# A change to a kernel

A Trainium2 kernel in raw Bass. Each change is traced through the code before it is run; then its result is given, and at the end why.

## The inputs

From the reference program:

~~~python
kernel_name = 'mk_seq_preln_d1_jaxref_r4_521079'
_drawn_inputs = setup_inputs
def setup_inputs(seed: int=0):
    np.random.seed(seed)
    _w = jnp.asarray
    def _L0_attn_setup():
        import jax, jax.numpy as jnp
        import numpy as np
        import math
        HIDDEN = 256
        HEADS = 16
        HEAD_DIM = HIDDEN // HEADS
        MAX_POS = 512
        BATCH = 2
        SEQ = 512
        key = jax.random.key(seed)
        ks = jax.random.split(key, 8)
        s = 0.02
        return {'hidden_states': jax.random.normal(ks[0], (BATCH, SEQ, HIDDEN), jnp.float32), 'Wq': jax.random.normal(ks[1], (HIDDEN, HIDDEN), jnp.float32) * s, 'bq': jnp.zeros((HIDDEN,), jnp.float32), 'Wk': jax.random.normal(ks[2], (HIDDEN, HIDDEN), jnp.float32) * s, 'bk': jnp.zeros((HIDDEN,), jnp.float32), 'Wv': jax.random.normal(ks[3], (HIDDEN, HIDDEN), jnp.float32) * s, 'bv': jnp.zeros((HIDDEN,), jnp.float32), 'dist_emb': jax.random.normal(ks[4], (2 * MAX_POS - 1, HEAD_DIM), jnp.float32) * s}
    _L0_attn_in = _L0_attn_setup()
    def _L0_ffn_setup():
        import jax, jax.numpy as jnp
        import numpy as np
        TOP_K = 2
        key = jax.random.key(seed)
        ks = jax.random.split(key, 7)
        B, L, D, H, E, S = (2, 512, 256, 128, 16, 512)
        s = lambda fan_in: (1.0 / np.sqrt(fan_in)).astype(np.float32)
        return {'x': jax.random.normal(ks[0], (B, L, D), jnp.float32), 'gate_w': jax.random.normal(ks[1], (E, D), jnp.float32) * s(D), 'w1': jax.random.normal(ks[2], (E, H, D), jnp.float32) * s(D), 'w2': jax.random.normal(ks[3], (E, D, H), jnp.float32) * s(H), 'sfc1': jax.random.normal(ks[4], (S, D), jnp.float32) * s(D), 'sfc2': jax.random.normal(ks[5], (S, D), jnp.float32) * s(D), 'sfc3': jax.random.normal(ks[6], (D, S), jnp.float32) * s(S)}
    _L0_ffn_in = _L0_ffn_setup()
    _d = {'L0_attn_hidden_states': _L0_attn_in['hidden_states'], 'L0_attn_Wq': _L0_attn_in['Wq'], 'L0_attn_bq': _L0_attn_in['bq'], 'L0_attn_Wk': _L0_attn_in['Wk'], 'L0_attn_bk': _L0_attn_in['bk'], 'L0_attn_Wv': _L0_attn_in['Wv'], 'L0_attn_bv': _L0_attn_in['bv'], 'L0_attn_dist_emb': _L0_attn_in['dist_emb'], 'L0_ffn_gate_w': _L0_ffn_in['gate_w'], 'L0_ffn_w1': _L0_ffn_in['w1'], 'L0_ffn_w2': _L0_ffn_in['w2'], 'L0_ffn_sfc1': _L0_ffn_in['sfc1'], 'L0_ffn_sfc2': _L0_ffn_in['sfc2'], 'L0_ffn_sfc3': _L0_ffn_in['sfc3']}
    _x0 = _d['L0_attn_hidden_states']
    _d['L0_attn_hidden_states'] = jax.random.normal(jax.random.fold_in(jax.random.key(seed), 1), (8, 1024, 256), dtype=_x0.dtype)
    del _x0
    return _d
def setup_inputs(seed=0):
    import zlib
    import numpy as np
    out = dict(_drawn_inputs(seed))
    spreads = {'L0_attn_bq': (0.0, 0.8), 'L0_attn_bk': (0.0, 0.8), 'L0_attn_bv': (0.0, 0.1)}
    factors = {'L0_attn_Wq': 3.877, 'L0_attn_Wk': 3.768, 'L0_attn_dist_emb': 8.0}
    for name, (base, spread) in spreads.items():
        noise = np.random.default_rng([zlib.crc32(name.encode()), seed]).standard_normal(out[name].shape)
        drawn = base * np.exp(spread * noise) if base else spread * noise
        out[name] = jnp.asarray(drawn.astype(out[name].dtype))
    for name, factor in factors.items():
        out[name] = (out[name] * factor).astype(out[name].dtype)
    return out
~~~

## The kernel

This version passes the check below. Parts that the changes do not touch are left out, as marked.

~~~python
from contextlib import ExitStack
import numpy as np
import concourse.bass as bass
from concourse import mybir
from concourse.alu_op_type import AluOpType as ALU
FP32 = mybir.dt.float32
BF16 = mybir.dt.bfloat16
U32 = mybir.dt.uint32
ACT = mybir.ActivationFunctionType
AXIS = mybir.AxisListType
P = 128
B, S, D = 8, 1024, 256
H, DH = 16, 16
BH = B * H
HG = H // 2
E, F = 16, 128
SH = 512
MAX_POS = 512
TABLE = 2 * S
EPS = 1e-5
DC = D // P
TOK = 512
TT = TOK // P
GROUPS = B * S // TOK
KT = S // P
PART_A = (0, 0, 0, 1, 1, 2)
PART_B = (0, 1, 2, 0, 1, 0)
ROWS = len(PART_A) * DH
HQ = 64
HK = HQ
ZQ = 256
WIN = HQ + P - 1
def wait_count(engine, semaphore, count):
    if not (isinstance(count, int) and count <= 0):
        engine.wait_ge(semaphore, count)
def wait_apart(engine, semaphore, count, passed):
    wait_count(engine, semaphore, count)
    if not isinstance(count, int):
        engine.sem_inc(passed, 1)
def all_groups(engine, group):
    group(0, 0, True)
    with engine.Fori(0, GROUPS // 2 - 1) as i:
        group(i * 2 + 1, 1, True)
        group(i * 2 + 2, 0, True)
    group(GROUPS - 1, 1, False)
def tokens_of(tensor, g):
    return tensor.rearrange("b (c t p) d -> (b c) p t d", c=S // TOK, p=P)[bass.ds(g, 1)].rearrange("o p t d -> (o p) t d")
def _bank_pair(ctx, nc, name):
    return ctx.enter_context(nc.psum_tensor(name, [P, 2, 512], FP32))
def project(nc, io, scratch):
    WIDE = 2 * DH * TABLE // P
    with ExitStack() as ctx:
        def sb(name, shape, dt=FP32):
            return ctx.enter_context(nc.sbuf_tensor(name, shape, dt))
        def sem(name):
            return ctx.enter_context(nc.semaphore(name))
# ... lines 57 to 75 left out
        psT = ctx.enter_context(nc.psum_tensor("p_psT", [P, DC, TOK], FP32))
        psQK = ctx.enter_context(nc.psum_tensor("psQK", [P, 4, TOK], FP32))
        psV = ctx.enter_context(nc.psum_tensor("psV", [P, TT, D], FP32))
# ... lines 79 to 88 left out
        STORES = 3 * 6 + 1
        with nc.Block() as block:
            @block.sync
            def _(sp):
                def load_x(g, par):
                    sp.dma_start(x_sb[:, par], tokens_of(io["x"], g)).then_inc(x_in[par], 16)
                def group(g, par, more):
                    if more:
                        sp.wait_ge(xn_ready, g + 1)
                        load_x((g + 2) % GROUPS, par)
                    for part, ready in enumerate((part1, part2, part3)):
                        sp.wait_ge(ready, g + 1)
                        for rows, first in (("q_rows", 0), ("k_rows", 2)):
                            dst = scratch[rows][part, bass.ds(g // 2 * 2, 2), :, :, par * TOK:(par + 1) * TOK]
                            sp.dma_start(dst.rearrange("g d h s -> (d h) g s"),
                                         parts[:, par, part, first:first + 2, :]).then_inc(stored[par], 16)
                        for tiles, first in (("q_tiles", 0), ("k_tiles", 2)):
                            for half in range(2):
                                dst = scratch[tiles][part, par * TOK // HK:(par + 1) * TOK // HK, bass.ds(g // 2 * 2 + half, 1)]
                                sp.dma_start(dst.rearrange("t g d h s -> (d h) (t g) s"),
                                             parts[:, par, part, first + half, :].rearrange("p (t s) -> p t s", s=HK)
                                             ).then_inc(stored[par], 16)
                    sp.wait_ge(v_ready, g + 1)
                    sp.dma_start(scratch["v"][bass.ds(g // 2, 1), :, par * TT:(par + 1) * TT, :].rearrange("o p t n -> p (o t) n"),
                                 v_sb[:, par]).then_inc(stored[par], 16)
                load_x(0, 0)
                sp.dma_start(ident[:, :], io["ident"]).then_inc(weights_in, 16)
                for w, name in ((wq, "wq_t"), (wk, "wk_t"), (wv, "wv_t")):
                    sp.dma_start(w[:, :, :], io[name].rearrange("(c p) n -> p c n", p=P)).then_inc(weights_in, 16)
                for bias, name in ((bias_q, "bq"), (bias_k, "bk")):
                    with nc.allow_non_contiguous_dma(reason="256 biases, once"):
                        sp.dma_start(bias[:, :], io[name].rearrange("(c p) -> p c", p=P)).then_inc(weights_in, 16)
                sp.dma_start(bias_v[:, :], io["bv"].rearrange("(a n) -> a n", a=1).to_broadcast([P, D])).then_inc(weights_in, 16)
                load_x(1, 1)
                low = S - MAX_POS
                n = 2 * MAX_POS - 1
                sp.dma_start(table[:, 1, 0:low], io["dist_t"][:, n - low:n]).then_inc(table_in, 16)
                sp.dma_start(table[:, 1, low:low + n], io["dist_t"]).then_inc(table_in, 16)
                sp.dma_start(table[:, 0, S - MAX_POS:S - MAX_POS + n], io["dist_rev"]).then_inc(table_in, 16)
                sp.dma_start(table[:, 0, S - MAX_POS + n:S - MAX_POS + n + low], io["dist_rev"][:, 0:low]).then_inc(table_in, 16)
                sp.wait_ge(table_filled, 3)
                for way in range(2):
                    sp.dma_start(wide[way * P // 2:(way + 1) * P // 2, :], table[:, way, :]).then_inc(wide_in, 16)
                sp.wait_ge(part_cut, 3)
                for g, part in enumerate(PART_B):
                    for way in range(2):
                        sp.dma_start(scratch["tables"][way, g * DH:(g + 1) * DH, :].rearrange("d (c j) -> (d c) j", j=WIDE),
                                     wide_parts[way * P // 2:(way + 1) * P // 2, part, :]).then_inc(tables_out, 16)
                all_groups(sp, group)
                sp.wait_ge(x_in[0], (GROUPS // 2 + 1) * 16)
                for par in range(2):
                    sp.wait_ge(stored[par], B * STORES * 16)
                sp.wait_ge(tables_out, 16 * 2 * len(PART_B))
            @block.gpsimd
            def _(pool):
                nc.gpsimd.memset(minus_half[:, :], -0.5).then_inc(consts_set, 1)
                pool.wait_ge(consts_set, 1)
                def group(g, par, more):
                    pool.wait_ge(var_ready, g + 1)
                    nc.gpsimd.tensor_tensor(rstd[:, par], var_eps[:, par], minus_half[:, :], ALU.pow).then_inc(rstd_ready, 1)
                all_groups(pool, group)
            @block.vector
            def _(dve):
                def normalise(g, par):
                    dve.wait_ge(x_in[par], (g // 2) * 16 + 16)
                    for t in range(TT):
                        nc.vector.bn_stats(stats[:, par, t], x_sb[:, par, t]).then_inc(stat_step, 1)
                    for t in range(TT):
                        wait_apart(dve, stat_step, g * 2 * TT + t + 1, dve_passed)
                        nc.vector.bn_aggr(moments[:, par, t], stats[:, par, t]).then_inc(stat_step, 1)
                    dve.wait_ge(stat_step, g * 2 * TT + 2 * TT)
                    nc.vector.tensor_scalar(var_eps[:, par], moments[:, par, :, 1], EPS, None, ALU.add).then_inc(var_ready, 1)
                    dve.wait_ge(rstd_ready, g + 1)
                    wait_count(dve, xT_psum, g - 1)
                    for t in range(TT):
                        ins = nc.vector.tensor_scalar(xn[:, par, t], x_sb[:, par, t], moments[:, par, t, 0:1],
                                                      rstd[:, par, t:t + 1], ALU.subtract, ALU.mult)
                    ins.then_inc(xn_ready, 1)
                def cut_tables():
                    dve.wait_ge(table_in, 64)
                    n = 2 * MAX_POS - 1
                    end = S - MAX_POS + n
                    nc.vector.tensor_copy(table[:, 1, end:TABLE], table[:, 1, end - 1:end].to_broadcast([DH, TABLE - end])
                                          ).then_inc(table_filled, 1)
                    first = S - MAX_POS
                    nc.vector.tensor_copy(table[:, 0, 0:first], table[:, 0, first:first + 1].to_broadcast([DH, first])
                                          ).then_inc(table_filled, 1)
                    nc.vector.memset(table[:, 0, TABLE - 1:TABLE], 0.0).then_inc(table_filled, 1)
                    dve.wait_ge(wide_in, 32)
                    for way, factor in ((0, -1.0), (1, 4.0)):
                        rows = wide[way * P // 2:(way + 1) * P // 2, :]
                        nc.vector.tensor_scalar(rows, rows, factor, None, ALU.mult).then_inc(table_step, 1)
                    for part in range(3):
                        dve.wait_ge(table_step, 2 + part)
                        nc.vector.tensor_copy(wide_parts[:, part], wide[:, :]).then_inc(part_cut, 1)
                        if part < 2:
                            dve.wait_ge(part_cut, part + 1)
                            nc.vector.tensor_tensor(wide[:, :], wide[:, :], wide_parts[:, part], ALU.subtract).then_inc(table_step, 1)
                def group(g, par, more):
                    if more:
                        normalise(g + 1, 1 - par)
                    dve.wait_ge(part1, g + 1)
                    wait_count(dve, part3, g)
                    nc.vector.tensor_tensor(rest[:, :], qk32[:, :], parts[:, par, 0].rearrange("p a t -> p (a t)"),
                                            ALU.subtract).then_inc(rest1, 1)
                    dve.wait_ge(v_psum, g + 1)
                    wait_count(dve, stored[par], g // 2 * STORES * 16)
                    nc.vector.tensor_tensor(v_sb[:, par], psV[:, :, :], bias_v[:, None, :].to_broadcast([P, TT, D]),
                                            ALU.add).then_inc(v_ready, 1)
                    dve.wait_ge(part2, g + 1)
                    nc.vector.tensor_tensor(parts[:, par, 2].rearrange("p a t -> p (a t)"), rest[:, :],
                                            parts[:, par, 1].rearrange("p a t -> p (a t)"), ALU.subtract).then_inc(part3, 1)
                normalise(0, 0)
                dve.wait_ge(weights_in, 7 * 16)
                nc.vector.tensor_scalar(bias_k4[:, :], bias_k[:, :], -0.25, None, ALU.mult).then_inc(bias_set, 1)
                cut_tables()
                all_groups(dve, group)
            @block.tensor
            def _(pe):
                def transpose_x(g, par):
                    pe.wait_ge(xn_ready, g + 1)
                    for c in range(DC):
                        for t in range(TT):
                            ins = nc.tensor.transpose(psT[:, c, t * P:(t + 1) * P], xn[:, par, t, c * P:(c + 1) * P], ident[:, :])
                    ins.then_inc(xT_psum, 1)
                def group(g, par, more):
                    pe.wait_ge(xT_ready, g + 1)
                    wait_count(pe, qk32_ready, g * 4)
                    for slot in range(4):
                        w, half = (wq, wk)[slot // 2], slot % 2
                        for c in range(DC):
                            ins = nc.tensor.matmul(psQK[:, slot, :], w[:, c, half * P:(half + 1) * P], xT[:, par, c, :],
                                                   start=c == 0, stop=c == DC - 1)
                        ins.then_inc(qk_psum, 1)
                    if more:
                        transpose_x(g + 1, 1 - par)
                    wait_count(pe, v_ready, g)
                    for t in range(TT):
                        for c in range(DC):
                            ins = nc.tensor.matmul(psV[:, t, :], xT[:, par, c, t * P:(t + 1) * P], wv[:, c, :],
                                                   start=c == 0, stop=c == DC - 1)
                    ins.then_inc(v_psum, 1)
                pe.wait_ge(weights_in, 7 * 16)
                transpose_x(0, 0)
                all_groups(pe, group)
            @block.scalar
            def _(act):
                def copy_x(g, par):
                    act.wait_ge(xT_psum, g + 1)
                    nc.scalar.activation(xT[:, par], psT[:, :, :], ACT.Copy).then_inc(xT_ready, 1)
                def group(g, par, more):
                    wait_count(act, rest1, g)
                    for slot in range(4):
                        bias, scale = ((bias_q, 1.0), (bias_k4, -0.25))[slot // 2]
                        act.wait_ge(qk_psum, g * 4 + slot + 1)
                        nc.scalar.activation(qk32[:, slot * TOK:(slot + 1) * TOK], psQK[:, slot, :], ACT.Identity,
                                             bias=bias[:, slot % 2:slot % 2 + 1], scale=scale).then_inc(qk32_ready, 1)
                    if more:
                        copy_x(g + 1, 1 - par)
                    act.wait_ge(qk32_ready, g * 4 + 4)
                    wait_count(act, stored[par], g // 2 * STORES * 16)
                    nc.scalar.activation(parts[:, par, 0].rearrange("p a t -> p (a t)"), qk32[:, :], ACT.Copy).then_inc(part1, 1)
                    act.wait_ge(rest1, g + 1)
                    nc.scalar.activation(parts[:, par, 1].rearrange("p a t -> p (a t)"), rest[:, :], ACT.Copy).then_inc(part2, 1)
                act.wait_ge(weights_in, 7 * 16)
                act.wait_ge(bias_set, 1)
                copy_x(0, 0)
                all_groups(act, group)
def position(nc, scratch):
    PER_BLOCK = 4
    QQ = S // (HQ * PER_BLOCK)
    BLOCKS = QQ * KT
    STEPS = 8
    LEAD = 4
    ORDER = [("query", 0), ("query", 1)] + [("key", step) for step in range(LEAD)]
    for step in range(2, STEPS):
        ORDER += [("query", step)] + [("key", step + LEAD - 2)] * (step + LEAD - 2 < STEPS)
    QS, KS = HQ // STEPS, P // STEPS
    PARTS = 8
    PQ = HQ // PARTS
    GROUPS6 = len(PART_A)
    with ExitStack() as ctx:
        def sb(name, shape, dt=FP32):
            return ctx.enter_context(nc.sbuf_tensor(name, shape, dt))
        def sem(name):
            return ctx.enter_context(nc.semaphore(name))
        queries = [sb(f"queries{h}", [ROWS, BH, HQ], BF16) for h in range(PER_BLOCK)]
        keys = sb("keys", [ROWS, 2, BH, HK], BF16)
        falling = [sb(f"falling{i}", [ROWS, WIN], BF16) for i in range(2)]
        rising = [sb(f"rising{i}", [ROWS, WIN], BF16) for i in range(2)]
        z = [sb(f"z{i}", [P, HQ, P]) for i in range(2)]
        q_ps = [_bank_pair(ctx, nc, f"q_ps{i}") for i in range(2)]
        k_ps = [_bank_pair(ctx, nc, f"k_ps{i}") for i in range(2)]
        keys_in = [sem(f"keys_in{half}") for half in range(2)]
        queries_in = [sem(f"queries_in{h}") for h in range(PER_BLOCK)]
        falling_in = [sem(f"falling_in{i}") for i in range(2)]
        rising_in = [sem(f"rising_in{i}") for i in range(2)]
        z_out = [[sem(f"z_out{i}_{part}") for part in range(PARTS)] for i in range(2)]
        pe_passed, sp_passed = sem("z_pe_passed"), sem("z_sp_passed")
        q_terms, q_copied, k_terms, k_added = sem("q_terms"), sem("q_copied"), sem("k_terms"), sem("k_added")
        with nc.Block() as block:
            @block.sync
            def _(sp):
                def load_queries(qq, h):
                    for g in range(GROUPS6):
                        sp.dma_start(queries[h][g * DH:(g + 1) * DH, :, :].rearrange("d (g h) s -> d g (h s)", h=HG),
                                     scratch["q_tiles"][PART_A[g], qq * PER_BLOCK + h].rearrange("g d h s -> d g (h s)")
                                     ).then_inc(queries_in[h], 16)
                def load_keys(kt, half):
                    for g in range(GROUPS6):
                        sp.dma_start(keys[g * DH:(g + 1) * DH, half].rearrange("d (g h) s -> d g (h s)", h=HG),
                                     scratch["k_tiles"][PART_A[g], bass.ds(kt * 2 + half, 1)].rearrange("o g d h s -> d (o g) (h s)")
                                     ).then_inc(keys_in[half], 16)
                def load_falling(qq, kt, h):
                    sp.dma_start(falling[h % 2][:, :], scratch["tables"][0, :, bass.ds(kt * P + (S - HQ - (qq * PER_BLOCK + h) * HQ), WIN)]
                                 ).then_inc(falling_in[h % 2], 16)
                def load_rising(qq, kt, h):
                    sp.dma_start(rising[h % 2][:, :], scratch["tables"][1, :, bass.ds((S - P + (qq * PER_BLOCK + h) * HQ) - kt * P, WIN)]
                                 ).then_inc(rising_in[h % 2], 16)
                def block_of(qq, kt, nxt, last=False):
                    for h in range(PER_BLOCK):
                        m = (kt + qq * KT) * PER_BLOCK + h
                        if h == PER_BLOCK - 1 and not last:
                            for half in range(2):
                                wait_apart(sp, k_terms, m * STEPS + (half + 1) * STEPS // 2, sp_passed)
                                load_keys(nxt[1], half)
                        wait_apart(sp, k_added, (m + 1) * STEPS, sp_passed)
                        for part in range(PARTS):
                            first = qq * PER_BLOCK * HQ + h * HQ + part * PQ
                            sp.dma_start(scratch["z"][first // ZQ][:, first % ZQ:first % ZQ + PQ, bass.ds(kt * P, P)],
                                         z[h % 2][:, part * PQ:(part + 1) * PQ, :]).then_inc(z_out[h % 2][part], 16)
                        load_rising(*((qq, kt) if h < 2 else nxt), (h + 2) % PER_BLOCK)
                        wait_apart(sp, q_terms, (m + 2) * STEPS, sp_passed)
                        load_falling(*((qq, kt) if h < 1 else nxt), (h + 3) % PER_BLOCK)
                        if nxt[0] == qq + 1:
                            for j in ((0, 1), (2,), (3,), ())[h]:
                                load_queries(qq + 1, j)
                for h in range(2):
                    load_queries(0, h)
                    load_falling(0, 0, h)
                    load_rising(0, 0, h)
                for half in range(2):
                    load_keys(0, half)
                for h in range(2, PER_BLOCK):
                    load_queries(0, h)
                sp.wait_ge(q_terms, STEPS)
                load_falling(0, 0, 2)
                for qq in range(QQ):
                    with sp.Fori(0, KT - 1) as kt:
                        block_of(qq, kt, (qq, kt + 1))
                    block_of(qq, KT - 1, (qq + 1, 0) if qq < QQ - 1 else (0, 0), last=qq == QQ - 1)
                for i in range(2):
                    for part in range(PARTS):
                        sp.wait_ge(z_out[i][part], BLOCKS * PER_BLOCK // 2 * 16)
                    sp.wait_ge(falling_in[i], (BLOCKS * PER_BLOCK // 2 + 2 - i) * 16)
                    sp.wait_ge(rising_in[i], (BLOCKS * PER_BLOCK // 2 + 1) * 16)
            @block.tensor
            def _(pe):
                def query_terms(m, h, step):
                    wait_count(pe, q_copied, m * STEPS + step - 1)
                    for i in range(QS):
                        q = step * QS + i
                        ins = nc.tensor.matmul(q_ps[step % 2][:, i // 4, (i % 4) * P:(i % 4 + 1) * P], queries[h][:, :, q],
                                               falling[h % 2][:, HQ - 1 - q:HQ - 1 - q + P], start=True, stop=True)
                    ins.then_inc(q_terms, 1)
                def key_terms(m, h, step):
                    pe.wait_ge(k_added, m * STEPS + max(step - 1, 0))
                    for i in range(KS):
                        k = step * KS + i
                        ins = nc.tensor.matmul(k_ps[step % 2][:, i // 8, (i % 8) * HQ:(i % 8 + 1) * HQ], keys[:, k // HK, :, k % HK],
                                               rising[h % 2][:, P - 1 - k:P - 1 - k + HQ], start=True, stop=True)
                    ins.then_inc(k_terms, 1)
                pe.wait_ge(queries_in[0], GROUPS6 * 16)
                pe.wait_ge(falling_in[0], 16)
                for step in range(STEPS):
                    query_terms(0, 0, step)
                with pe.Fori(0, BLOCKS) as n:
                    for h in range(PER_BLOCK):
                        m = n * PER_BLOCK + h
                        pe.wait_ge(rising_in[h % 2], (n * 2 + h // 2 + 1) * 16)
                        pe.wait_ge(falling_in[(h + 1) % 2], (n * 2 + (h + 1) // 2 + 1) * 16)
                        quarter = n // KT if h < PER_BLOCK - 1 else ((n + 1) % BLOCKS) // KT
                        pe.wait_ge(queries_in[(h + 1) % PER_BLOCK], (quarter + 1) * GROUPS6 * 16)
                        for kind, step in ORDER:
                            if kind == "query":
                                query_terms(m + 1, (h + 1) % PER_BLOCK, step)
                            else:
                                if h == 0 and step % (STEPS // 2) == 0:
                                    pe.wait_ge(keys_in[step // (STEPS // 2)], (n + 1) * GROUPS6 * 16)
                                key_terms(m, h, step)
            @block.scalar
            def _(act):
                def copy(m, h, step):
                    act.wait_ge(q_terms, m * STEPS + step + 1)
                    nc.scalar.activation(z[h % 2][:, step * QS:(step + 1) * QS, :],
                                         q_ps[step % 2][:, :, :].rearrange("p a (q k) -> p (a q) k", k=P), ACT.Copy).then_inc(q_copied, 1)
                for step in range(STEPS):
                    copy(0, 0, step)
                with act.Fori(0, BLOCKS) as n:
                    for h in range(PER_BLOCK):
                        for step in range(STEPS):
                            if step % (STEPS // PARTS) == 0:
                                act.wait_ge(z_out[(h + 1) % 2][step // (STEPS // PARTS)], (n * 2 + (h + 1) // 2) * 16)
                            copy(n * PER_BLOCK + h + 1, (h + 1) % PER_BLOCK, step)
            @block.vector
            def _(dve):
                with dve.Fori(0, BLOCKS) as n:
                    for h in range(PER_BLOCK):
                        m = n * PER_BLOCK + h
                        dve.wait_ge(q_copied, (m + 1) * STEPS)
                        for step in range(STEPS):
                            dve.wait_ge(k_terms, m * STEPS + step + 1)
                            part = z[h % 2][:, :, step * KS:(step + 1) * KS].rearrange("p q k -> p k q")
                            nc.vector.tensor_tensor(part, k_ps[step % 2][:, :, :].rearrange("p a (k q) -> p (a k) q", q=HQ),
                                                    part, ALU.add).then_inc(k_added, 1)
def attend(nc, io, scratch, ctx_all):
    GT = 4
    VW = 32
    HALF = KT // 2
    ZSLOTS = 4
    ROW_DMAS = len(PART_A) + len(PART_B)
    with ExitStack() as ctx:
        def sb(name, shape, dt=FP32):
            return ctx.enter_context(nc.sbuf_tensor(name, shape, dt))
        def sem(name):
            return ctx.enter_context(nc.semaphore(name))
        ident = sb("a_ident", [P, P])
        q_rows = [sb(f"q_rows{i}", [ROWS, S], BF16) for i in range(2)]
        k_rows = [sb(f"k_rows{i}", [ROWS, S], BF16) for i in range(2)]
        z = [sb(f"a_z{i}", [P, S]) for i in range(ZSLOTS)]
        scores = [sb(f"scores{i}", [P, S]) for i in range(GT)]
        minus_max = sb("minus_max", [P, GT])
        probs = [sb(f"probs{i}", [P, S]) for i in range(2)]
        probs_t = [sb(f"probs_t{i}", [P, KT, GT * P]) for i in range(2)]
        v_batch = sb("v_batch", [P, 2, KT, H, DH])
        v_head = [sb(f"v_head{i}", [P, KT, VW]) for i in range(2)]
        pv_sb = sb("pv_sb", [P, P])
        inv_sum = sb("inv_sum", [P, GT])
        qk_ps = [_bank_pair(ctx, nc, f"qk_ps{i}") for i in range(2)]
        pt_ps = [ctx.enter_context(nc.psum_tensor(f"pt_ps{i}", [P, HALF, P], FP32)) for i in range(2)]
        pv_ps = ctx.enter_context(nc.psum_tensor("pv_ps", [P, 512], FP32))
        back_ps = ctx.enter_context(nc.psum_tensor("back_ps", [P, 512], FP32))
        ident_in, v_in, v_head_ready, v_head_set = sem("ident_in"), sem("v_in"), sem("v_head_ready"), sem("v_head_set")
        rows_in = [sem(f"rows_in{i}") for i in range(2)]
        z_in = [sem(f"z_in{i}") for i in range(ZSLOTS)]
        dve_passed, pool_passed = sem("a_dve_passed"), sem("a_pool_passed")
        qk_done, scores_ready, exp_done = sem("qk_done"), sem("scores_ready"), sem("exp_done")
        transposed = [sem(f"transposed{i}") for i in range(2)]
        copied = [sem(f"copied{i}") for i in range(2)]
        pv_done, pv_copied, back_done, inv_ready, ctx_written = (
            sem(n) for n in ("pv_done", "pv_copied", "back_done", "inv_ready", "ctx_written"))
        with nc.Block() as block:
            @block.sync
            def _(sp):
                def load_rows(h, slot, batch):
                    rows, name, pattern = ((q_rows, "q_rows", PART_A), (k_rows, "k_rows", PART_B))[batch // 2]
                    for g in range(batch % 2 * 3, batch % 2 * 3 + 3):
                        sp.dma_start(rows[slot][g * DH:(g + 1) * DH, :],
                                     scratch[name][pattern[g], bass.ds(h // HG, 1), :, bass.ds(h % HG, 1), :].rearrange("g d h s -> (g d) (h s)")
                                     ).then_inc(rows_in[slot], 16)
                def load_z(h, t):
                    sp.dma_start(z[t % ZSLOTS][:, :], scratch["z"][t * P // ZQ][bass.ds(h, 1), t * P % ZQ:t * P % ZQ + P, :].rearrange(
                        "o q k -> (o q) k")).then_inc(z_in[t % ZSLOTS], 16)
                def head(h, slot, last=False):
                    if not last:
                        wait_count(sp, qk_done, h * KT)
                    for t in range(KT):
                        if not last and t < 4:
                            load_rows(h + 1, 1 - slot, t)
                        if not (last and t >= KT - ZSLOTS):
                            sp.wait_ge(scores_ready, h * KT + t + 1)
                            load_z(h + (t + ZSLOTS) // KT, (t + ZSLOTS) % KT)
                sp.dma_start(ident[:, :], io["ident"]).then_inc(ident_in, 16)
                for t in range(ZSLOTS):
                    load_rows(0, 0, t)
                    load_z(0, t)
                head(0, 0)
                with sp.Fori(0, BH // 2 - 1) as i:
                    head(i * 2 + 1, 1)
                    head(i * 2 + 2, 0)
                head(BH - 1, 1, last=True)
            @block.gpsimd
            def _(pool):
                def load_v(b):
                    pool.dma_start(v_batch[:, bass.ds(b % 2, 1)].rearrange("p o t h d -> p (o t) (h d)"),
                                   scratch["v"][bass.ds(b % B, 1)].rearrange("o p t n -> (o p) t n")).then_inc(v_in, 16)
                def head_v(b, h):
                    for slot in range(2):
                        n = b * H + h
                        wait_apart(pool, pv_done, n * 2 - 1 + slot, pool_passed)
                        nc.gpsimd.tensor_copy(v_head[slot][:, :, 0:DH],
                                              v_batch[:, bass.ds(b % 2, 1), :, bass.ds(h, 1), :].rearrange("p o t i d -> p (o t i) d")
                                              ).then_inc(v_head_ready, 1)
                for slot in range(2):
                    nc.gpsimd.memset(v_head[slot][:, :, :], 0.0).then_inc(v_head_set, 1)
                pool.wait_ge(v_head_set, 2)
                for slot in range(2):
                    nc.gpsimd.memset(v_head[slot][:, :, DH:DH + 1], 1.0).then_inc(v_head_set, 1)
                pool.wait_ge(v_head_set, 4)
                load_v(0)
                pool.wait_ge(v_in, 16)
                head_v(0, 0)
                with pool.Fori(1, H) as h:
                    head_v(0, h)
                with pool.Fori(1, B) as b:
                    load_v(b)
                    wait_apart(pool, v_in, b * 16 + 16, pool_passed)
                    with pool.Fori(0, H) as h:
                        head_v(b, h)
            @block.tensor
            def _(pe):
                def scores_of(h, t, slot):
                    n = h * KT + t
                    if t == 0:
                        pe.wait_ge(rows_in[slot], (h // 2 + 1) * ROW_DMAS * 16)
                    if isinstance(n, int) and n in (2, 3):
                        pe.wait_ge(scores_ready, n - 1)
                    for c in range(S // 512):
                        ins = nc.tensor.matmul(qk_ps[t % 2][:, c, :], q_rows[slot][:, t * P:(t + 1) * P],
                                               k_rows[slot][:, c * 512:(c + 1) * 512], start=True, stop=True)
                    ins.then_inc(qk_done, 1)
                def transpose_probs(h, t, back=None):
                    n = h * KT + t
                    if isinstance(n, int) and n == 0:
                        pe.wait_ge(exp_done, 1)
                    for half in range(2):
# ... lines 515 to 517 left out
                    for half in range(2):
                        for k in range(HALF):
                            kt = half * HALF + k
                            ins = nc.tensor.transpose(pt_ps[half][:, k, :], probs[t % 2][:, kt * P:(kt + 1) * P], ident[:, :])
                        ins.then_inc(transposed[half], 1)
                def products(g, slot, part):
                    if part == 0:
                        wait_count(pe, pv_copied, g)
                        pe.wait_ge(v_head_ready, g + 1)
                    for kt in range(part * 2, part * 2 + 2):
                        for j in range(GT):
                            ins = nc.tensor.matmul(pv_ps[j * VW:(j + 1) * VW, 0:P], v_head[slot][:, kt, :],
                                                   probs_t[slot][:, kt, j * P:(j + 1) * P], start=kt == 0, stop=kt == KT - 1)
                    if part == GT - 1:
                        ins.then_inc(pv_done, 1)
                def transpose_back(g):
                    nc.tensor.transpose(back_ps[:, 0:P], pv_sb[:, :], ident[:, :]).then_inc(back_done, 1)
                def head(h, slot, first=False, last=False):
                    for t in range(KT):
                        g = h * 2 + t // GT
                        if t < KT - 2:
                            scores_of(h, t + 2, slot)
                        elif not last:
                            scores_of(h + 1, t + 2 - KT, 1 - slot)
                        if t % GT == 0 and not first:
                            products(g - 2, t // GT, GT - 1)
                        elif t % GT > 0 and not (first and t < GT):
                            products(g - 1, 1 - t // GT, t % GT - 1)
                        transpose_probs(h, t, back=g - 2 if t % GT == 2 and not first else None)
                pe.wait_ge(ident_in, 16)
                scores_of(0, 0, 0)
                scores_of(0, 1, 0)
                head(0, 0, first=True)
                with pe.Fori(0, BH // 2 - 1) as i:
                    head(i * 2 + 1, 1)
                    head(i * 2 + 2, 0)
                head(BH - 1, 1, last=True)
                groups = BH * 2
                products(groups - 2, 0, GT - 1)
# ... lines 557 to 567 left out
            def _(act):
                def exponentials(h, t):
                    n = h * KT + t
                    act.wait_ge(scores_ready, n + 1)
                    nc.scalar.activation(probs[t % 2][:, :], scores[t % GT][:, :], ACT.Exp, scale=-1.0,
                                         bias=minus_max[:, t % GT:t % GT + 1]).then_inc(exp_done, 1)
                def copy_half(h, t):
                    n, g = h * KT + t, h * 2 + t // GT
                    act.wait_ge(transposed[1], n + 1)
                    nc.scalar.activation(probs_t[t // GT][:, HALF:KT, (t % GT) * P:(t % GT + 1) * P], pt_ps[1][:, :, :],
                                         ACT.Copy).then_inc(copied[1], 1)
                def copy_products(g):
                    act.wait_ge(pv_done, g + 1)
                    nc.scalar.activation(pv_sb[:, :], pv_ps[:, 0:P], ACT.Copy).then_inc(pv_copied, 1)
                def head(h, first=False):
                    for t in range(KT):
                        exponentials(h, t)
                        if t > 0:
                            copy_half(h, t - 1)
                        elif not first:
                            copy_half(h - 1, KT - 1)
                        if t % GT == 0 and not first:
                            copy_products(h * 2 + t // GT - 2)
                head(0, first=True)
                with act.Fori(0, BH // 2 - 1) as i:
                    head(i * 2 + 1)
                    head(i * 2 + 2)
                head(BH - 1)
                groups = BH * 2
                copy_half(BH - 1, KT - 1)
                copy_products(groups - 2)
                copy_products(groups - 1)
            @block.vector
            def _(dve):
                def add_positions(h, t):
                    n = h * KT + t
                    dve.wait_ge(z_in[t % ZSLOTS], (h * 2 + t // ZSLOTS + 1) * 16)
                    wait_apart(dve, qk_done, n + 1, dve_passed)
                    nc.vector.tensor_tensor_reduce(
                        out=scores[t % GT][:, :], in0=qk_ps[t % 2][:, :, :].rearrange("p a k -> p (a k)"), in1=z[t % ZSLOTS][:, :],
                        scale=1.0, scalar=3.0e38, op0=ALU.add, op1=ALU.min,
                        accum_out=minus_max[:, t % GT:t % GT + 1]).then_inc(scores_ready, 1)
                def copy_half(h, t):
                    n, g = h * KT + t, h * 2 + t // GT
                    dve.wait_ge(transposed[0], n + 1)
                    nc.vector.tensor_copy(probs_t[t // GT][:, 0:HALF, (t % GT) * P:(t % GT + 1) * P], pt_ps[0][:, :, :]
                                          ).then_inc(copied[0], 1)
                back = back_ps[:, 0:P].rearrange("q (j v) -> q j v", v=VW)
                def invert(g):
                    dve.wait_ge(back_done, g + 1)
                    nc.vector.reciprocal(inv_sum[:, :], back[:, :, DH]).then_inc(inv_ready, 1)
                def normalise(h, g, half):
                    dve.wait_ge(inv_ready, g + 1)
                    out = ctx_all[:, bass.ds(h, 1), half * GT:(half + 1) * GT, :].rearrange("p o j d -> p (o j) d")
                    nc.vector.tensor_tensor(out, back[:, :, 0:DH], inv_sum[:, :, None].to_broadcast([P, GT, DH]), ALU.mult
                                            ).then_inc(ctx_written, 1)
                def head(h, first=False, last=False):
                    for t in range(KT):
                        if t < KT - 1:
                            add_positions(h, t + 1)
                        elif not last:
                            add_positions(h + 1, 0)
                        if t % GT == 3 and not first:
                            invert(h * 2 + t // GT - 2)
                        if t > 0:
                            copy_half(h, t - 1)
                        elif not first:
                            copy_half(h - 1, KT - 1)
                        if t % GT == 3 and not first:
                            normalise(h - 1, h * 2 + t // GT - 2, t // GT)
                add_positions(0, 0)
                head(0, first=True)
                with dve.Fori(0, BH // 2 - 1) as i:
                    head(i * 2 + 1)
                    head(i * 2 + 2)
                head(BH - 1, last=True)
                groups = BH * 2
                copy_half(BH - 1, KT - 1)
                for half in range(2):
                    invert(groups - 2 + half)
                    normalise(BH - 1, groups - 2 + half, half)
def mix(nc, io, ctx_all):
    SU = SH // P
    UNITS = SU + E
    with ExitStack() as ctx:
        def sb(name, shape, dt=FP32):
            return ctx.enter_context(nc.sbuf_tensor(name, shape, dt))
        def sem(name):
            return ctx.enter_context(nc.semaphore(name))
# ... lines 657 to 691 left out
        psT = ctx.enter_context(nc.psum_tensor("m_psT", [P, DC, TOK], FP32))
        logits_ps = psT[:, 0, 0:TT * E].rearrange("p (t e) -> p t e", e=E)
        dispatch_ps = psT[0:3 * E, 1, 0:TOK // 2].bitcast(BF16)
        first_ps = [ctx.enter_context(nc.psum_tensor(f"first_ps{i}", [P, TOK], FP32)) for i in range(2)]
        second_ps = [ctx.enter_context(nc.psum_tensor(f"second_ps{i}", [P, TOK], FP32)) for i in range(2)]
        y_ps = ctx.enter_context(nc.psum_tensor("y_ps", [P, TT, D], FP32))
# ... lines 698 to 707 left out
        STAT_STEPS = 2 * TT
        GATE_STEPS = 12 + 2 * TT
# ... lines 710 to 713 left out
        ADD, STATS, AGGREGATE, NORM, TRANSPOSE, LOGITS, TOP, PLACE, GAP_EXP, WEIGHT, HIT, SPREAD, CUT, DISPATCH = (
            1, 2, 3, 4, 6, 8, 9, 10, 11, 12, 13, 14, 15, 17)
        with nc.Block() as block:
            @block.sync
            def _(sp):
                def load_x(g, par):
                    sp.dma_start(x_sb[:, par], tokens_of(io["x"], g)).then_inc(x_in[par], 16)
                def group(g, par, more):
                    if more:
                        sp.wait_ge(x2_ready, g + 1)
                        load_x((g + 2) % GROUPS, par)
                    sp.wait_ge(y_ready, g + 1)
                    sp.dma_start(tokens_of(io["out"], g), y_sb[:, :, :]).then_inc(y_out, 16)
                for g in range(2):
                    load_x(g, g)
                for name, dst in gate_loads + loads:
                    src = io[name]
                    arrived = gate_in if (name, dst) in gate_loads else weights_in
                    if name in ("gate_t", "sfc1_t", "sfc2_t", "sfc3_t"):
                        src = src.rearrange("(c p) n -> p c n", p=P)
                    elif name == "w1_t":
                        src = src.rearrange("e (c p) f -> p c e f", p=P)
                        for c in range(DC):
                            sp.dma_start(dst[:, c], src[:, c]).then_inc(arrived, 16)
                        continue
                    elif name == "w2_t":
                        src = src.rearrange("e f d -> f e d")
                    sp.dma_start(dst, src).then_inc(arrived, 16)
                all_groups(sp, group)
                sp.wait_ge(x_in[0], (GROUPS // 2 + 1) * 16)
                sp.wait_ge(y_out, GROUPS * 16)
            @block.gpsimd
            def _(pool):
                nc.gpsimd.memset(minus_half[:, :], -0.5).then_inc(consts_set, 1)
                pool.wait_ge(consts_set, 1)
                with pool.Fori(0, GROUPS) as g:
                    pool.wait_ge(var_ready, g + 1)
                    nc.gpsimd.tensor_tensor(rstd[:, :], var_eps[:, :], minus_half[:, :], ALU.pow).then_inc(rstd_ready, 1)
            @block.vector
            def _(dve):
                steps = [0]
                def step(ins):
                    steps[0] += 1
                    ins.then_inc(gate_step, 1)
                def settle(g):
                    wait_apart(dve, gate_step, g * GATE_STEPS + steps[0], dve_passed)
# ... lines 760 to 830 left out
                def output(g, par):
                    dve.wait_ge(unit_out, (g + 1) * UNITS)
                    wait_count(dve, y_out, g * 16)
                    nc.vector.tensor_tensor(y_sb[:, :, :], y_ps[:, :, :], x2[:, par], ALU.add).then_inc(y_ready, 1)
                def group(g, par, more):
                    for u in range(UNITS):
                        n = g * UNITS + u
                        dve.wait_ge(silu_ready, n + 1)
                        wait_count(dve, unit_out, n - 1)
                        nc.vector.tensor_tensor(hidden[u % 2][:, :], second_ps[u % 2][:, :], silu[u % 2][:, :], ALU.mult
                                                ).then_inc(hidden_ready, 1)
                        if u == 0 and not (isinstance(g, int) and g == 0):
                            output(g - 1, 1 - par)
                        if more:
                            before_units(g + 1, 1 - par, u)
# ... lines 846 to 851 left out
            def _(pe):
# ... lines 853 to 873 left out
                def unit_products(g, par, u):
                    wait_count(pe, hidden_ready, g * UNITS + u - 1)
                    for c in range(DC):
                        w = sfc1[:, c, u * P:(u + 1) * P] if u < SU else w1[:, c, u - SU, :]
                        nc.tensor.matmul(first_ps[u % 2][:, :], w, xT[par][:, c, :], start=c == 0, stop=c == DC - 1)
                    if u < SU:
                        for c in range(DC):
                            ins = nc.tensor.matmul(second_ps[u % 2][:, :], sfc2[:, c, u * P:(u + 1) * P], xT[par][:, c, :],
                                                   start=c == 0, stop=c == DC - 1)
                    else:
                        if u == SU:
                            pe.wait_ge(dispatch_ready, g + 1)
                        ins = nc.tensor.matmul(second_ps[u % 2][:, :], select[:, u - SU, :], dispatch_t[par][:, :], start=True, stop=True)
                    ins.then_inc(unit_in, 1)
                def unit_output(g, u):
                    pe.wait_ge(hidden_ready, g * UNITS + u + 1)
                    if u == 0:
                        wait_count(pe, y_ready, g)
                    w = sfc3[:, u, :] if u < SU else w2[:, u - SU, :]
                    for t in range(TT):
                        ins = nc.tensor.matmul(y_ps[:, t, :], hidden[u % 2][:, t * P:(t + 1) * P], w,
                                               start=u == 0 and t % 2 == 0, stop=u == UNITS - 1, skip_group_check=True)
                    ins.then_inc(unit_out, 1)
                def group(g, par, more):
                    for u in range(UNITS):
                        unit_products(g, par, u)
                        if u > 0:
                            unit_output(g, u - 1)
                        elif not (isinstance(g, int) and g == 0):
                            unit_output(g - 1, UNITS - 1)
                        if more:
                            before_units(g + 1, 1 - par, u)
# ... lines 906 to 912 left out
            def _(act):
                def before_units(g, par, stage):
                    if stage == TRANSPOSE:
                        act.wait_ge(xT_psum, g + 1)
                        nc.scalar.activation(xT[par][:, :, :], psT[:, :, :], ACT.Copy).then_inc(xT_ready, 1)
                    elif stage == GAP_EXP:
                        act.wait_ge(gap_ready, g + 1)
                        nc.scalar.activation(gap_exp[:, :], gap[:, :], ACT.Exp).then_inc(gap_exp_ready, 1)
                    elif stage == DISPATCH:
                        act.wait_ge(dispatch_psum, g + 1)
                        nc.scalar.activation(dispatch_t[par][:, :], dispatch_ps, ACT.Copy).then_inc(dispatch_ready, 1)
                def group(g, par, more):
                    for u in range(UNITS):
                        n = g * UNITS + u
                        act.wait_ge(unit_in, n + 1)
                        wait_count(act, hidden_ready, n - 1)
                        nc.scalar.activation(silu[u % 2][:, :], first_ps[u % 2][:, :], ACT.Silu).then_inc(silu_ready, 1)
                        if more:
                            before_units(g + 1, 1 - par, u)
                for stage in range(UNITS):
                    before_units(0, 0, stage)
                all_groups(act, group)
def build(nc, io, phases=("project", "position", "attend", "mix")):
    scratch = {
        "q_rows": nc.dram_tensor("q_rows_all", [3, BH // HG, DH, HG, S], BF16).ap(),
        "k_rows": nc.dram_tensor("k_rows_all", [3, BH // HG, DH, HG, S], BF16).ap(),
        "q_tiles": nc.dram_tensor("q_tiles_all", [3, S // HQ, BH // HG, DH, HG, HQ], BF16).ap(),
        "k_tiles": nc.dram_tensor("k_tiles_all", [3, S // HK, BH // HG, DH, HG, HK], BF16).ap(),
        "tables": nc.dram_tensor("tables", [2, ROWS, TABLE], BF16).ap(),
        "v": nc.dram_tensor("v_all", [B, P, KT, D], FP32).ap(),
        "z": [nc.dram_tensor(f"z_all{i}", [BH, ZQ + 1, S], FP32).ap() for i in range(S // ZQ)],
# ... lines 944 to 946 left out
    with nc.sbuf_tensor("ctx_all", [P, BH, KT, DH], FP32) as ctx_all:
        attend(nc, io, scratch, ctx_all)
        mix(nc, io, ctx_all)
def kernel(L0_attn_hidden_states, L0_attn_Wq, L0_attn_bq, L0_attn_Wk, L0_attn_bk, L0_attn_Wv, L0_attn_bv,
           L0_attn_dist_emb, L0_ffn_gate_w, L0_ffn_w1, L0_ffn_w2, L0_ffn_sfc1, L0_ffn_sfc2, L0_ffn_sfc3):
    import ml_dtypes
    import concourse.bacc as bacc
    from concourse.bass_utils import run_bass_kernel_spmd
    select = np.zeros((3, E, E, P), ml_dtypes.bfloat16)
# ... lines 956 to 958 left out
    def width_first(a):
        a = np.asarray(a)
        return np.swapaxes(a.reshape(*a.shape[:-1], 2, HG, DH), -1, -2).reshape(a.shape)
    arrays = {
        "x": L0_attn_hidden_states, "bq": width_first(L0_attn_bq), "bk": width_first(L0_attn_bk), "bv": L0_attn_bv,
# ... lines 964 to 971 left out
    }
    nc = bacc.Bacc("TRN2", target_bir_lowering=False, num_devices=1)
    io, in_map = {}, {}
    for name, a in arrays.items():
        a = np.ascontiguousarray(a)
        in_map[f"in_{name}"] = a
        io[name] = nc.dram_tensor(f"in_{name}", a.shape, mybir.dt.from_np(a.dtype), kind="ExternalInput").ap()
    io["out"] = nc.dram_tensor("out_x", [B, S, D], FP32, kind="ExternalOutput").ap()
    build(nc, io)
    return run_bass_kernel_spmd(nc, [in_map], core_ids=[0]).results[0]["out_x"]
~~~

## The check

Each version is built for the chip and then run in the instruction-level simulator with its race detector on. The run must end, and the outputs must be finite and agree with the reference within bounds. A version can fail by a data race, a semaphore race, a deadlock, NaN or inf, wrong values, a read of memory that it has not written, or a refusal by the build. The simulator fills memory that was never written with NaN and refuses most reads of bytes that still belong to an earlier tile.

## Change 1, to the kernel above

~~~diff
--- before.py
+++ after.py
@@ -289,6 +289,8 @@
         with nc.Block() as block:
             @block.sync
             def _(sp):
+                def key_tile(qq, j):
+                    return j if qq % 2 == 0 else KT - 1 - j
                 def load_queries(qq, h):
                     for g in range(GROUPS6):
                         sp.dma_start(queries[h][g * DH:(g + 1) * DH, :, :].rearrange("d (g h) s -> d g (h s)", h=HG),
@@ -305,9 +307,9 @@
                 def load_rising(qq, kt, h):
                     sp.dma_start(rising[h % 2][:, :], scratch["tables"][1, :, bass.ds((S - P + (qq * PER_BLOCK + h) * HQ) - kt * P, WIN)]
                                  ).then_inc(rising_in[h % 2], 16)
-                def block_of(qq, kt, nxt, last=False):
+                def block_of(qq, j, kt, nxt, last=False):
                     for h in range(PER_BLOCK):
-                        m = (kt + qq * KT) * PER_BLOCK + h
+                        m = (j + qq * KT) * PER_BLOCK + h
                         if h == PER_BLOCK - 1 and not last:
                             for half in range(2):
                                 wait_apart(sp, k_terms, m * STEPS + (half + 1) * STEPS // 2, sp_passed)
@@ -320,9 +322,9 @@
                         load_rising(*((qq, kt) if h < 2 else nxt), (h + 2) % PER_BLOCK)
                         wait_apart(sp, q_terms, (m + 2) * STEPS, sp_passed)
                         load_falling(*((qq, kt) if h < 1 else nxt), (h + 3) % PER_BLOCK)
-                        if nxt[0] == qq + 1:
-                            for j in ((0, 1), (2,), (3,), ())[h]:
-                                load_queries(qq + 1, j)
+                        if last and qq < QQ - 1:
+                            for used in ((0, 1), (2,), (3,), ())[h]:
+                                load_queries(qq + 1, used)
                 for h in range(2):
                     load_queries(0, h)
                     load_falling(0, 0, h)
@@ -334,9 +336,9 @@
                 sp.wait_ge(q_terms, STEPS)
                 load_falling(0, 0, 2)
                 for qq in range(QQ):
-                    with sp.Fori(0, KT - 1) as kt:
-                        block_of(qq, kt, (qq, kt + 1))
-                    block_of(qq, KT - 1, (qq + 1, 0) if qq < QQ - 1 else (0, 0), last=qq == QQ - 1)
+                    with sp.Fori(0, KT - 1) as j:
+                        block_of(qq, j, key_tile(qq, j), (qq, key_tile(qq, j + 1)))
+                    block_of(qq, KT - 1, key_tile(qq, KT - 1), ((qq + 1) % QQ, key_tile(qq, KT - 1)), last=True)
                 for i in range(2):
                     for part in range(PARTS):
                         sp.wait_ge(z_out[i][part], BLOCKS * PER_BLOCK // 2 * 16)
@@ -374,7 +376,7 @@
                                 query_terms(m + 1, (h + 1) % PER_BLOCK, step)
                             else:
                                 if h == 0 and step % (STEPS // 2) == 0:
-                                    pe.wait_ge(keys_in[step // (STEPS // 2)], (n + 1) * GROUPS6 * 16)
+                                    pe.wait_ge(keys_in[step // (STEPS // 2)], (n // KT * (KT - 1) + n % KT + 1) * GROUPS6 * 16)
                                 key_terms(m, h, step)
             @block.scalar
             def _(act):
~~~

### Trace

1. The hunks, in order.
 - `key_tile(qq, j)`: new helper; `j` for even `qq`, `KT - 1 - j` for odd.
 - `block_of` takes `j` and `kt` apart; `m = (j + qq * KT) * PER_BLOCK + h`, used in the `k_terms`, `k_added` and `q_terms` thresholds.
 - The query prefetch condition becomes `last and qq < QQ - 1`; the inner variable becomes `used`. It touches `queries[h]` and `queries_in[h]`.
 - The driver loop passes serpentine tiles, and each quarter's final block gets `last=True`. This alters the loads of `keys`, `falling`, `rising` and the z columns stored.
 - The PE threshold on `keys_in[half]` becomes `(n // KT * (KT - 1) + n % KT + 1) * GROUPS6 * 16`.

2. Constants: S = 1024, KT = 8, HQ = 64, PER_BLOCK = 4, so QQ = 4, BLOCKS = 32, STEPS = 8 and GROUPS6 = 6. A key load adds 6 × 16 = 96 to each `keys_in[half]`.

3. Does the number of key loads agree with the PE's thresholds? `load_keys(0, half)` runs once up front. Each `qq` then issues loads at h = 3 of j = 0..6 and none at j = 7 because of `not last`. Before block n = 8·qq + j, the loads issued are 1 + 7·qq + j. The PE expression gives 7·qq + j + 1. For n = 0 it is 1 (96), for n = 7 it is 8 (768), for n = 8 it is 7 + 0 + 1 = 8 (768), for n = 9 it is 9, for n = 20 (qq 2, j 4) it is 14 + 4 + 1 = 19, and for n = 31 it is 21 + 7 + 1 = 29. SP issues 1 + 28 = 29. No starvation, so a hang on `keys_in` is closed.

4. Are the keys left in SBUF the right ones when a load is skipped? Quarter 0 ends on `key_tile(0, 7)` = 7 and quarter 1 begins on `key_tile(1, 0)` = 7. Quarter 1 ends on 7 − 7 = 0 and quarter 2 begins on 0. Quarter 2 ends on 7, quarter 3 begins on 7 and ends on 0. The tile in `keys` is the one needed at n = 8, 16 and 24. Inside a quarter, `load_keys(nxt[1], half)` takes `key_tile(qq, j + 1)`: for qq = 1, j = 0 it loads tile 6, which block 9 uses with kt = 7 − 1 = 6.

5. Do the windows follow the same tile? At h = 0 SP loads `falling` for h = 3 with (qq, kt); at h = 1, 2, 3 it loads `nxt` for h = 0, 1, 2. `rising` uses (qq, kt) for h < 2, else `nxt` for h = 0, 1. At the end of quarter 0, `nxt` is (1, 7), which is block 8. At the end of quarter 1 it is (2, 0), block 16. At the end of quarter 3 it is `((3 + 1) % 4, 0)` = (0, 0), the same dummy prefetch as before. PE consumes m in order and z is stored with `bass.ds(kt * P, P)` for the current kt; all eight column tiles are visited once per quarter. Values agree.

6. Bounds. `falling` starts at kt·128 + 960 − 64·(4qq + h); at kt = 7 and query tile 0 it is 1856, plus 191 = 2047, within 2048. For the lowest, kt = 0 and query tile 15 gives 0. `rising` starts at 896 + 64·tile − 128·kt: minimum 0, maximum 1856. In odd quarters the loop has j = 0..6, so kt runs 7..1 and the next tile 6..0; `kt * 2 + half` stays in 0..15. Closed.

7. Does the skipped load also drop a wait something else needed? The removed pair at a quarter's last h = 3 is `wait_apart(sp, k_terms, ...)`, directly before `load_keys`. The z store still waits `k_added` at (m + 1)·8, and DVE reaches that only after `dve.wait_ge(k_terms, m * STEPS + step + 1)` for all steps, so `load_rising` overwriting `rising[h % 2]` follows the last matmul that read it. `load_falling` follows `q_terms` at (m + 2)·8. Neither rested on the removed wait.

8. Can a `keys` load now overwrite a tile in use? Take load 9, issued in block 8 (j = 0, qq = 1). At h = 3, m = 35: half 0 waits `k_terms` ≥ 284 and half 1 waits ≥ 288. Half 0 is read by steps 0..3 and half 1 by steps 4..7, so both are finished for m = 35, the last user of tile 7. If `m` still used kt, odd quarters would fail here, but `m` uses `j`. The end of block 7 issues no key write at all.

9. Could `keys_in` be met by foreign increments? Six DMAs share each semaphore, and the Trainium skill's DMA page warns that a later transfer's early engine completions can fill an earlier count. Load 9 starts only after `k_terms` shows PE past h = 0 of block 8, hence past the wait for 768. That wait was already satisfied by block 7's identical threshold, with all of load 8 landed. Every wait therefore names the total of all loads that could have been issued.

10. Query prefetch: the old condition `nxt[0] == qq + 1` held only in the final blocks of quarters 0..2; `last and qq < QQ - 1` selects the same blocks. `queries_in` thresholds `(quarter + 1) * 96` stand. In the final block, loading slots 0 and 1 at h = 0 follows `q_terms` (m + 2)·8, which covers PE's use of slot h = 1. Renaming to `used` also avoids rebinding `j`.

11. Are the register expressions of a supported form? `KT - 1 - j` is an integer minus a loop value; `(S - P + ...) - kt * P` already subtracts a loop expression from an integer. `n // KT` and `(n + 1) % BLOCKS` already occur in PE waits, so `n % KT` adds no new operator. Semaphore values peak at 29·96 = 2784 for keys, lower than before.

12. Final waits: z stores are 32·4 per part over two slots, 64·16 each as waited; `falling` and `rising` counts are unaltered. The lines left out in `build` are not needed for this count.

13. Weighing: no fault was found. The riskiest access is PE reading `keys` in blocks 8, 16 and 24 without a fresh load; the equality of `key_tile(qq, KT - 1)` and `key_tile(qq + 1, 0)`, with the threshold `n // KT * (KT - 1) + n % KT + 1`, closes it. The small remaining risk is in lowering the longer expressions. The forecast is a pass.

Verdict before the run: it passes the check (chance of passing: 91 in 100).

### Result

The version passed the check.

## Why change 1 passed

A near version was refused by the build:

~~~text
negative_wait: it waits on a semaphore against a negative constant, or a register that may be negative, for which a chip waits for ever: leave such a wait out: ['PE_tmp_2533']
loaded_wait: it waits on a semaphore against a value that is loaded from memory and that nothing bounds; a chip waits for ever on a negative one: load it with value_load(min_val=, max_val=), which asserts them, or wait against max(value, 0): ['PE_tmp_2533']
~~~

From that version to this one:

~~~diff
--- before.py
+++ after.py
@@ -377,5 +377,5 @@
                             else:
                                 if h == 0 and step % (STEPS // 2) == 0:
-                                    pe.wait_ge(keys_in[step // (STEPS // 2)], (n + 1 - n // KT) * GROUPS6 * 16)
+                                    pe.wait_ge(keys_in[step // (STEPS // 2)], (n // KT * (KT - 1) + n % KT + 1) * GROUPS6 * 16)
                                 key_terms(m, h, step)
             @block.scalar
~~~

The schedule skips the key load at a quarter's end, so the PE's `keys_in` threshold must count loads, not blocks. `(n // KT * (KT - 1) + n % KT + 1) * GROUPS6 * 16` does so: 768 at both n = 7 and n = 8, 864 at n = 9, and 2784 at n = 31, matching 29 loads of 96. The tile left in `keys` is right because `key_tile(qq, KT - 1)` equals `key_tile(qq + 1, 0)`, and `m` keeps counting with `j`, so the SP waits still follow the PE's order.

The near version differs only in that expression. `(n + 1 - n // KT)` has the same value for every n from 0 to 31, never below 1, so the count was not at fault. The message refuses `PE_tmp_2533` as a register that may be negative, with nothing that bounds it. Likely the check bounds the two terms separately: n + 1 from 1 to 32, less `n // KT` from 0 to 3, reaches −2. The new form only adds and multiplies terms that cannot be negative. The rule is the message's. Neither form's behaviour on a chip is shown (not run).

The trace in hindsight. The forecast was right. Step 3 decided the counts, step 4 the reuse of tiles, and step 8 the overwrite, with 284 and 288 correct for m = 35. Step 11 is incomplete: it checks that the operators are supported but never asks whether the wait's register can be bounded at zero or above, which is what the near version failed. Step 13 leaves a doubt about "lowering the longer expressions"; the result settles that this build accepts them. No step rested on left-out lines: step 12 only notes that they are not needed.

To carry over. When a change makes a loop wait against a computed load count, check the count at each boundary where a load is skipped, and also that the expression is visibly non-negative: a subtraction of two terms from the loop value can be refused even though its true value is never below 1.
